# A change to a kernel

A Trainium2 kernel in Tile. Each change is traced through the code before it is run; then its result is given, and at the end why.

## The reference

~~~python
import numpy as np
import jax
import jax.numpy as jnp
def _softmax(x, axis=-1):
    return jax.nn.softmax(x, axis=axis)
def _gelu(x):
    return jax.nn.gelu(x, approximate=True)
def _silu(x):
    return jax.nn.silu(x)
def _sigmoid(x):
    return jax.nn.sigmoid(x)
def _layernorm(x, axis=-1, eps=1e-05):
    m = jnp.mean(x, axis=axis, keepdims=True)
    v = jnp.var(x, axis=axis, keepdims=True)
    return (x - m) / jnp.sqrt(v + eps)
def _scatter_add(tgt, idx, src, axis=0):
    return tgt.at[idx].add(src)
def _segment_sum(src, seg, n):
    return jax.ops.segment_sum(src, seg, n)
kernel_name = 'mk_seq_preln_d1_jaxref_r4_29c9e0'
def setup_inputs(seed: int=0):
    np.random.seed(seed)
    _w = jnp.asarray
    def _L0_attn_setup():
        import jax, jax.numpy as jnp
        import numpy as np
        NUM_HEADS = 16
        def _l2_normalize_complex(z):
            n = jnp.sqrt(jnp.sum(jnp.abs(z) ** 2, axis=-1, keepdims=True))
            return z / n
        key = jax.random.key(seed)
        k1, k2, k3, k4 = jax.random.split(key, 4)
        B, S, D = (4, 1024, 512)
        scale = 1.0 / np.sqrt(D)
        return {'x': jax.random.normal(k1, (B, S, D), dtype=jnp.float32), 'W_q': jax.random.normal(k2, (D, D), dtype=jnp.float32) * scale, 'W_kv': jax.random.normal(k3, (D, D), dtype=jnp.float32) * scale, 'W_o': jax.random.normal(k4, (D, D), dtype=jnp.float32) * scale}
    _L0_attn_in = _L0_attn_setup()
    def _L0_ffn_setup():
        import jax, jax.numpy as jnp
        import numpy as np
        B, S, H, I = (1, 64, 512, 1536)
        def _quantized_matmul(x, w, scale):
            wq = w.astype(jnp.float8_e4m3fn).astype(x.dtype)
            y = jnp.einsum('bsi,io->bso', x, wq)
            return y * scale
        key = jax.random.key(seed)
        ks = jax.random.split(key, 7)
        return {'x': jax.random.normal(ks[0], (B, S, H), dtype=jnp.float32), 'gate_w': jax.random.normal(ks[1], (H, I), dtype=jnp.float32) * 0.02, 'up_w': jax.random.normal(ks[2], (H, I), dtype=jnp.float32) * 0.02, 'down_w': jax.random.normal(ks[3], (I, H), dtype=jnp.float32) * 0.02, 'gate_scale': jax.random.uniform(ks[4], (I,), dtype=jnp.float32, minval=0.5, maxval=1.5), 'up_scale': jax.random.uniform(ks[5], (I,), dtype=jnp.float32, minval=0.5, maxval=1.5), 'down_scale': jax.random.uniform(ks[6], (H,), dtype=jnp.float32, minval=0.5, maxval=1.5)}
    _L0_ffn_in = _L0_ffn_setup()
    _d = {'L0_attn_x': _L0_attn_in['x'], 'L0_attn_W_q': _L0_attn_in['W_q'], 'L0_attn_W_kv': _L0_attn_in['W_kv'], 'L0_attn_W_o': _L0_attn_in['W_o'], 'L0_ffn_gate_w': _L0_ffn_in['gate_w'], 'L0_ffn_up_w': _L0_ffn_in['up_w'], 'L0_ffn_down_w': _L0_ffn_in['down_w'], 'L0_ffn_gate_scale': _L0_ffn_in['gate_scale'], 'L0_ffn_up_scale': _L0_ffn_in['up_scale'], 'L0_ffn_down_scale': _L0_ffn_in['down_scale']}
    _x0 = _d['L0_attn_x']
    _d['L0_attn_x'] = jax.random.normal(jax.random.fold_in(jax.random.key(seed), 1), (4, 512, 512), dtype=_x0.dtype)
    del _x0
    return _d
def reference(L0_attn_x, L0_attn_W_q, L0_attn_W_kv, L0_attn_W_o, L0_ffn_gate_w, L0_ffn_up_w, L0_ffn_down_w, L0_ffn_gate_scale, L0_ffn_up_scale, L0_ffn_down_scale):
    def _L0_attn_ref(x, W_q, W_kv, W_o):
        import jax, jax.numpy as jnp
        import numpy as np
        NUM_HEADS = 16
        def _l2_normalize_complex(z):
            n = jnp.sqrt(jnp.sum(jnp.abs(z) ** 2, axis=-1, keepdims=True))
            return z / n
        B, S, D = x.shape
        H = NUM_HEADS
        hd = D // H
        q = (x @ W_q.T).reshape(B, S, H, hd)
        kv = (x @ W_kv.T).reshape(B, S, H, hd)
        qf = jnp.fft.fft(q, axis=-1)
        kvf = jnp.fft.fft(kv, axis=-1)
        qf = _l2_normalize_complex(qf)
        kvf = _l2_normalize_complex(kvf)
        kvf = jnp.cumsum(kvf, axis=1)
        qv = qf * kvf
        values_hat = jnp.fft.ifft(qv, axis=-1).real.astype(x.dtype)
        values_hat = values_hat.reshape(B, S, D)
        return values_hat @ W_o.T
    def _L0_ffn_ref(x, gate_w, up_w, down_w, gate_scale, up_scale, down_scale):
        import jax, jax.numpy as jnp
        import numpy as np
        B, S, H, I = (1, 64, 512, 1536)
        def _quantized_matmul(x, w, scale):
            wq = w.astype(jnp.float8_e4m3fn).astype(x.dtype)
            y = jnp.einsum('bsi,io->bso', x, wq)
            return y * scale
        gate = jax.nn.silu(_quantized_matmul(x, gate_w, gate_scale))
        up = _quantized_matmul(x, up_w, up_scale)
        fuse = gate * up
        return _quantized_matmul(fuse, down_w, down_scale)
    x = L0_attn_x
    x = x + _L0_attn_ref(_layernorm(x, axis=-1), L0_attn_W_q, L0_attn_W_kv, L0_attn_W_o)
    x = x + _L0_ffn_ref(_layernorm(x, axis=-1), L0_ffn_gate_w, L0_ffn_up_w, L0_ffn_down_w, L0_ffn_gate_scale, L0_ffn_up_scale, L0_ffn_down_scale)
    return x
_drawn_inputs = setup_inputs
def setup_inputs(seed=0):
    import zlib
    import numpy as np
    out = dict(_drawn_inputs(seed))
    spreads = {}
    factors = {}
    for name, (base, spread) in spreads.items():
        noise = np.random.default_rng([zlib.crc32(name.encode()), seed]).standard_normal(out[name].shape)
        drawn = base * np.exp(spread * noise) if base else spread * noise
        out[name] = jnp.asarray(drawn.astype(out[name].dtype))
    for name, factor in factors.items():
        out[name] = (out[name] * factor).astype(out[name].dtype)
    return out
~~~

## The kernel

This version passes the check below.

~~~python
from contextlib import ExitStack
import concourse.bass as bass
import concourse.tile as tile
from concourse import mybir
from concourse._compat import with_exitstack
F32 = mybir.dt.float32
I32 = mybir.dt.int32
AF = mybir.ActivationFunctionType
ALU = mybir.AluOpType
AX = mybir.AxisListType
PSUM = bass.MemoryType.PSUM
P = 128
HD = 32
HK = HD // 2
EPS = 1e-5
E4M3_MIN_NORMAL = 2.0**-6
E4M3_OVERFLOW = 464.0
ROUNDER = 1.5 * 2.0**20
HUGE = 3.0e38
@with_exitstack
def tile_fft_attention_then_fp8_ffn(
    ctx: ExitStack,
    tc: tile.TileContext,
    x: bass.AP,
    w_q: bass.AP,
    w_kv: bass.AP,
    w_oT: bass.AP,
    gate_w: bass.AP,
    up_w: bass.AP,
    down_w: bass.AP,
    gate_scale: bass.AP,
    up_scale: bass.AP,
    down_scale: bass.AP,
    tables: bass.AP,
    out: bass.AP,
):
    nc = tc.nc
    B, S, D = x.shape
    FF = gate_w.shape[1]
    H = D // HD
    KC = D // P
    MC = FF // P
    TC = S // P
    const = ctx.enter_context(tc.tile_pool(name="const", bufs=1))
    work = ctx.enter_context(tc.tile_pool(name="work", bufs=2))
    ps = ctx.enter_context(tc.tile_pool(name="ps", bufs=2, space=PSUM))
    tab = const.tile([P, 5, P], F32, name="tab")
    nc.sync.dma_start(tab, tables)
    fwd, inv, tri, ones, ident = (tab[:, i, :] for i in range(5))
    xt = {}
    def load_x(b, c):
        t = work.tile([P, D], F32, tag="x", name=f"x_{b}_{c}", bufs=3)
        nc.sync.dma_start(t, x[b, c * P : (c + 1) * P, :])
        xt[b, c] = t
    chunks = [(b, c) for b in range(B) for c in range(TC)]
    load_x(*chunks[0])
    wq = const.tile([P, KC, D], F32, name="wq")
    wkv = const.tile([P, KC, D], F32, name="wkv")
    wo = const.tile([P, KC, D], F32, name="wo")
    wg = const.tile([P, KC, FF], F32, name="wg")
    wu = const.tile([P, KC, FF], F32, name="wu")
    wd = const.tile([P, MC, D], F32, name="wd")
    gus = const.tile([P, 2, MC], F32, name="gus")
    dsc = const.tile([P, D], F32, name="dsc")
    nhalf = const.tile([P, 2 * H], F32, name="nhalf")
    nc.gpsimd.memset(nhalf, -0.5)
    setup = tc.tile_pool(name="setup", bufs=3)
    sp = setup.__enter__()
    raw = []
    for i, w in enumerate((w_q, w_kv, w_oT)):
        t = sp.tile([P, KC, D], F32, tag="st", name=f"raw{i}")
        (nc.scalar if i == 1 else nc.sync).dma_start(t, w.rearrange("(k p) n -> p k n", p=P))
        raw.append(t)
    for w, src in ((wg, gate_w), (wu, up_w)):
        for k in range(KC):
            nc.gpsimd.dma_start(w[:, k, :], src[k * P : (k + 1) * P, :])
    for g in range(MC // KC):
        nc.gpsimd.dma_start(
            wd[:, g * KC : (g + 1) * KC, :],
            down_w[g * KC * P : (g + 1) * KC * P, :].rearrange("(k p) n -> p k n", p=P),
        )
    nc.scalar.dma_start(gus[:, 0, :], gate_scale)
    nc.scalar.dma_start(gus[:, 1, :], up_scale)
    nc.scalar.dma_start(dsc, down_scale.partition_broadcast(P))
    for w, r in ((wq, raw[0]), (wkv, raw[1])):
        for i in range(KC):
            pw = ps.tile([P, D], F32, tag="mm", name="pw", bufs=3)
            for j in range(KC):
                nc.tensor.matmul(
                    pw[:, j * P : (j + 1) * P],
                    lhsT=r[:, j, i * P : (i + 1) * P],
                    rhs=fwd,
                    start=True,
                    stop=True,
                )
            nc.scalar.copy(w[:, i, :], pw)
    for j in range(KC):
        pw = ps.tile([P, D], F32, tag="mm", name="pw", bufs=3)
        nc.tensor.matmul(pw, lhsT=inv, rhs=raw[2][:, j, :], start=True, stop=True)
        nc.scalar.copy(wo[:, j, :], pw)
    QN = 512
    def quantize(w):
        t = sp.tile([P, 3, QN], F32, tag="st", name="qt")
        a, m, big = (t[:, i, :] for i in range(3))
        nc.scalar.activation(a, w, AF.Abs)
        nc.gpsimd.tensor_scalar(big, a, E4M3_OVERFLOW, HUGE, ALU.is_gt, ALU.mult)
        nc.vector.tensor_scalar(
            m.bitcast(I32), w.bitcast(I32), 0x7F800000, None, ALU.bitwise_and
        )
        nc.vector.scalar_tensor_tensor(m, m, E4M3_MIN_NORMAL, big, ALU.max, ALU.add)
        nc.vector.scalar_tensor_tensor(a, m, ROUNDER, w, ALU.mult, ALU.add)
        nc.vector.scalar_tensor_tensor(w, m, -ROUNDER, a, ALU.mult, ALU.add)
    to_quantize = [
        w[:, k, n : n + QN] for w in (wg, wu) for k in range(KC) for n in range(0, FF, QN)
    ] + [wd[:, k, :] for k in range(MC)]
    def norm_transpose(src, dst, name):
        st = work.tile([P, 6], F32, tag="st6", name=f"st_{name}")
        nc.vector.bn_stats(st, src)
        mv = work.tile([P, 2], F32, tag="mv", name=f"mv_{name}")
        nc.vector.bn_aggr(mv, st)
        rstd = work.tile([P, 1], F32, tag="rstd", name=f"rstd_{name}")
        nc.gpsimd.tensor_scalar(rstd, mv[:, 1:2], EPS, None, ALU.add)
        nc.gpsimd.tensor_tensor(rstd, rstd, nhalf[:, 0:1], ALU.pow)
        xn = work.tile([P, D], F32, tag="xn", name=f"xn_{name}")
        nc.vector.tensor_scalar(xn, src, mv[:, 0:1], rstd, ALU.subtract, ALU.mult)
        transpose(xn, dst, name)
    def transpose(src, dst, name):
        pt = ps.tile([P, KC, P], F32, tag="tp", name=f"pt_{name}")
        for k in range(KC):
            nc.tensor.transpose(pt[:, k, :], src[:, k * P : (k + 1) * P], ident)
        nc.scalar.copy(dst, pt)
    def heads(t):
        return t.rearrange("p (h f) -> p h f", f=HD)
    yt = {}
    ynT = {}
    def attention(b):
        ynT[b] = work.tile([P, KC, S], F32, tag="ynT", name=f"ynT_{b}")
        before = None
        last = None
        for c in range(TC):
            nm = f"{b}_{c}"
            i = b * TC + c
            if i + 1 < len(chunks):
                load_x(*chunks[i + 1])
            xc = xt.pop((b, c))
            xnT = work.tile([P, KC, P], F32, tag="T", name=f"xnT_{nm}", bufs=3)
            norm_transpose(xc, xnT, f"a{nm}")
            spec = []
            ss = work.tile([P, 2, H], F32, tag="ss", name=f"ss_{nm}")
            for j, w in enumerate((wq, wkv)):
                pq = ps.tile([P, D], F32, tag="mm", name=f"pq{j}_{nm}", bufs=3)
                for k in range(KC):
                    nc.tensor.matmul(
                        pq, lhsT=xnT[:, k, :], rhs=w[:, k, :], start=k == 0, stop=k == KC - 1
                    )
                sq = work.tile([P, D], F32, tag="tmp", name=f"sq{j}_{nm}")
                nc.scalar.activation(sq, pq, AF.Square)
                nc.vector.tensor_reduce(ss[:, j, :], heads(sq), AX.X, ALU.add)
                spec.append(pq)
            rn = work.tile([P, 2, H], F32, tag="rn", name=f"rn_{nm}")
            nc.gpsimd.tensor_tensor(
                rn.rearrange("p a h -> p (a h)"),
                ss.rearrange("p a h -> p (a h)"),
                nhalf,
                ALU.pow,
            )
            qn = work.tile([P, D], F32, tag="qn", name=f"qn_{nm}")
            kn = work.tile([P, D], F32, tag="kn", name=f"kn_{nm}", bufs=3)
            for j, t in enumerate((qn, kn)):
                nc.vector.tensor_tensor(
                    heads(t),
                    heads(spec[j]),
                    rn[:, j, :].unsqueeze(2).to_broadcast([P, H, HD]),
                    ALU.mult,
                )
            yield
            if c == 1:
                before = last
            elif c > 1:
                s = work.tile([P, D], F32, tag="ksum", name=f"ksum_{nm}")
                nc.gpsimd.tensor_tensor(s, before, last, ALU.add)
                before = s
            last = kn
            cum = ps.tile([P, D], F32, tag="mm", name=f"cum_{nm}", bufs=3)
            if c > 0:
                nc.tensor.matmul(cum, lhsT=ones, rhs=before, start=True, stop=False)
            nc.tensor.matmul(cum, lhsT=tri, rhs=kn, start=c == 0, stop=True)
            qv = work.tile([P, D], F32, tag="qv", name=f"qv_{nm}")
            cross = work.tile([P, D], F32, tag="tmp", name=f"cross_{nm}")
            qh, ch, vh, xh = heads(qn), heads(cum), heads(qv), heads(cross)
            nc.vector.tensor_tensor(qv, qn, cum, ALU.mult)
            nc.vector.tensor_tensor(xh[:, :, :HK], qh[:, :, :HK], ch[:, :, HK:], ALU.mult)
            nc.vector.tensor_tensor(xh[:, :, HK:], qh[:, :, HK:], ch[:, :, :HK], ALU.mult)
            nc.gpsimd.tensor_tensor(
                vh[:, :, 1:HK], vh[:, :, 1:HK], vh[:, :, HK + 1 :], ALU.subtract
            )
            nc.gpsimd.tensor_tensor(
                vh[:, :, HK + 1 :], xh[:, :, 1:HK], xh[:, :, HK + 1 :], ALU.add
            )
            yield
            qvT = work.tile([P, KC, P], F32, tag="T", name=f"qvT_{nm}", bufs=3)
            transpose(qv, qvT, f"v{nm}")
            po = ps.tile([P, D], F32, tag="mm", name=f"po_{nm}", bufs=3)
            for k in range(KC):
                nc.tensor.matmul(
                    po, lhsT=qvT[:, k, :], rhs=wo[:, k, :], start=k == 0, stop=k == KC - 1
                )
            y = work.tile([P, D], F32, tag="y", name=f"y_{nm}", bufs=2 * TC)
            nc.vector.tensor_tensor(y, po, xc, ALU.add)
            yt[b, c] = y
            yield
            norm_transpose(y, ynT[b][:, :, c * P : (c + 1) * P], f"f{nm}")
            yield
    def ffn(b):
        yT = ynT.pop(b)
        fused = []
        for m in range(MC):
            pgu = []
            for j, w in enumerate((wg, wu)):
                p = ps.tile([P, S], F32, tag="gu", name=f"gu{j}_{b}_{m}", bufs=3)
                for k in range(KC):
                    nc.tensor.matmul(
                        p,
                        lhsT=w[:, k, m * P : (m + 1) * P],
                        rhs=yT[:, k, :],
                        start=k == 0,
                        stop=k == KC - 1,
                    )
                pgu.append(p)
            g = fp.tile([P, S], F32, tag="g", name=f"g_{b}_{m}", bufs=2)
            nc.scalar.activation(g, pgu[0], AF.Silu, scale=gus[:, 0, m : m + 1])
            f = fp.tile([P, S], F32, tag="f", name=f"f_{b}_{m}", bufs=MC)
            nc.vector.scalar_tensor_tensor(
                f, pgu[1], gus[:, 1, m : m + 1], g, ALU.mult, ALU.mult
            )
            fused.append(f)
            yield
        for c in range(TC):
            pd = ps.tile([P, D], F32, tag="mm", name=f"pd_{b}_{c}", bufs=3)
            for m in range(MC):
                nc.tensor.matmul(
                    pd,
                    lhsT=fused[m][:, c * P : (c + 1) * P],
                    rhs=wd[:, m, :],
                    start=m == 0,
                    stop=m == MC - 1,
                )
            o = fp.tile([P, D], F32, tag="o", name=f"o_{b}_{c}", bufs=2)
            nc.vector.tensor_tensor(o, pd, dsc, ALU.mult)
            nc.gpsimd.tensor_tensor(o, o, yt.pop((b, c)), ALU.add)
            nc.sync.dma_start(out[b, c * P : (c + 1) * P, :], o)
            yield
    steps = 4 * TC
    done = 0
    for n, _ in enumerate(attention(0)):
        upto = len(to_quantize) * (n + 1) // steps
        for w in to_quantize[done:upto]:
            quantize(w)
        done = upto
    setup.__exit__(None, None, None)
    fp = ctx.enter_context(tc.tile_pool(name="ffn", bufs=2))
    for b in range(1, B):
        f = ffn(b - 1)
        for _ in attention(b):
            next(f, None)
        for _ in f:
            pass
    for _ in ffn(B - 1):
        pass
def _tables():
    import numpy as np
    n = np.arange(HD)[:, None]
    k = np.arange(1, HK)[None, :]
    a = 2.0 * np.pi * ((n * k) % HD) / HD
    one, alt = np.ones((HD, 1)), 1.0 - 2.0 * (n % 2)
    rt = 1.0 / np.sqrt(HD)
    fwd = np.concatenate([one * rt, np.cos(a) / 4, alt * rt, np.sin(a) / 4], axis=1)
    inv = np.concatenate([one, np.cos(a), alt, np.sin(a)], axis=1) / HD
    t = np.zeros((P, 5, P), np.float32)
    t[:, 0] = np.kron(np.eye(P // HD), fwd)
    t[:, 1] = np.kron(np.eye(P // HD), inv)
    t[:, 2] = np.triu(np.ones((P, P)))
    t[:, 3] = 1.0
    t[:, 4] = np.eye(P)
    return t
def kernel(**inputs):
    import numpy as np
    import concourse.bacc as bacc
    from concourse.bass_utils import run_bass_kernel_spmd
    def chunked(v):
        return np.ascontiguousarray(np.asarray(v).reshape(-1, P).T)
    given = {k: np.asarray(v) for k, v in inputs.items()}
    sent = {
        "x": given["L0_attn_x"],
        "w_q": given["L0_attn_W_q"],
        "w_kv": given["L0_attn_W_kv"],
        "w_oT": given["L0_attn_W_o"].T,
        "gate_w": given["L0_ffn_gate_w"],
        "up_w": given["L0_ffn_up_w"],
        "down_w": given["L0_ffn_down_w"],
        "gate_scale": chunked(given["L0_ffn_gate_scale"]),
        "up_scale": chunked(given["L0_ffn_up_scale"]),
        "down_scale": given["L0_ffn_down_scale"],
        "tables": _tables(),
    }
    nc = bacc.Bacc("TRN2", target_bir_lowering=False, num_devices=1)
    arrays, args = {}, []
    for name, a in sent.items():
        a = np.ascontiguousarray(a)
        arrays[f"in_{name}"] = a
        args.append(
            nc.dram_tensor(f"in_{name}", a.shape, mybir.dt.from_np(a.dtype), kind="ExternalInput").ap()
        )
    args.append(nc.dram_tensor("out_0", given["L0_attn_x"].shape, F32, kind="ExternalOutput").ap())
    with tile.TileContext(nc) as tc:
        tile_fft_attention_then_fp8_ffn(tc, *args)
    r = run_bass_kernel_spmd(nc, [arrays], core_ids=[0])
    return r.results[0]["out_0"]
~~~

## The check

Each version is built for the chip and then run in the instruction-level simulator with its race detector on. The run must end, and the outputs must be finite and agree with the reference within bounds. A version can fail by a data race, a semaphore race, a deadlock, NaN or inf, wrong values, a read of memory that it has not written, or a refusal by the build. The simulator fills memory that was never written with NaN and refuses most reads of bytes that still belong to an earlier tile. Tile gives a tile its slot at its first write; tiles of one tag take their slots in the order in which the code first writes them, while other ready work may be reordered; a deadlock over slots is found when the kernel is built. The race detector takes semaphore waits and drains, with what follows from them, as order. Queue order serves between TensorE's matmuls and transposes, except in the row-tile case below; on another engine it does not order a compute instruction's write after an earlier compute instruction's read, whatever the distance. It also counts as data races, when nothing orders them, two engines on one PSUM bank and 32-partition quadrant, reads included; two matmuls from different row tiles of one tiling mode into one bank and quadrant; and two Pool instructions in which different Q7 cores both read or both write the same 16 partitions, the cores being counted from each operand's start partition. A wait on an engine's compute instruction covers its earlier compute instructions. Most reads of SBUF or PSUM bytes last written under another tensor's name are refused, padding included.

## Change 1, to the kernel above

~~~diff
--- before.py
+++ after.py
@@ -5,6 +5,7 @@
 from concourse._compat import with_exitstack
 F32 = mybir.dt.float32
 I32 = mybir.dt.int32
+F32R = mybir.dt.float32r
 AF = mybir.ActivationFunctionType
 ALU = mybir.AluOpType
 AX = mybir.AxisListType
@@ -41,50 +42,54 @@
     KC = D // P
     MC = FF // P
     TC = S // P
+    NB = FF // S
     const = ctx.enter_context(tc.tile_pool(name="const", bufs=1))
+    big = ctx.enter_context(tc.tile_pool(name="big", bufs=7))
     work = ctx.enter_context(tc.tile_pool(name="work", bufs=2))
     ps = ctx.enter_context(tc.tile_pool(name="ps", bufs=2, space=PSUM))
+    dram = ctx.enter_context(tc.tile_pool(name="dram", bufs=1, space=bass.MemoryType.DRAM))
+    chunks = [(b, c) for b in range(B) for c in range(TC)]
+    N = len(chunks)
     tab = const.tile([P, 5, P], F32, name="tab")
     nc.sync.dma_start(tab, tables)
     fwd, inv, tri, ones, ident = (tab[:, i, :] for i in range(5))
     xt = {}
-    def load_x(b, c):
-        t = work.tile([P, D], F32, tag="x", name=f"x_{b}_{c}", bufs=3)
+    def load_x(i):
+        b, c = chunks[i]
+        t = work.tile([P, D], F32, tag="x", name=f"x_{b}_{c}", bufs=4)
         nc.sync.dma_start(t, x[b, c * P : (c + 1) * P, :])
-        xt[b, c] = t
-    chunks = [(b, c) for b in range(B) for c in range(TC)]
-    load_x(*chunks[0])
-    wq = const.tile([P, KC, D], F32, name="wq")
-    wkv = const.tile([P, KC, D], F32, name="wkv")
-    wo = const.tile([P, KC, D], F32, name="wo")
-    wg = const.tile([P, KC, FF], F32, name="wg")
-    wu = const.tile([P, KC, FF], F32, name="wu")
-    wd = const.tile([P, MC, D], F32, name="wd")
+        xt[i] = t
+    def big_tile(name, dtype=F32):
+        return big.tile([P, KC, D], dtype, tag="big", name=name)
+    load_x(0)
+    raw = []
+    for i, w in enumerate((w_q, w_kv, w_oT)):
+        t = big_tile(f"raw{i}")
+        (nc.scalar if i == 1 else nc.sync).dma_start(t, w.rearrange("(k p) n -> p k n", p=P))
+        raw.append(t)
+        if i == 1:
+            load_x(1)
     gus = const.tile([P, 2, MC], F32, name="gus")
     dsc = const.tile([P, D], F32, name="dsc")
-    nhalf = const.tile([P, 2 * H], F32, name="nhalf")
-    nc.gpsimd.memset(nhalf, -0.5)
-    setup = tc.tile_pool(name="setup", bufs=3)
-    sp = setup.__enter__()
-    raw = []
-    for i, w in enumerate((w_q, w_kv, w_oT)):
-        t = sp.tile([P, KC, D], F32, tag="st", name=f"raw{i}")
-        (nc.scalar if i == 1 else nc.sync).dma_start(t, w.rearrange("(k p) n -> p k n", p=P))
-        raw.append(t)
-    for w, src in ((wg, gate_w), (wu, up_w)):
-        for k in range(KC):
-            nc.gpsimd.dma_start(w[:, k, :], src[k * P : (k + 1) * P, :])
-    for g in range(MC // KC):
-        nc.gpsimd.dma_start(
-            wd[:, g * KC : (g + 1) * KC, :],
-            down_w[g * KC * P : (g + 1) * KC * P, :].rearrange("(k p) n -> p k n", p=P),
-        )
     nc.scalar.dma_start(gus[:, 0, :], gate_scale)
     nc.scalar.dma_start(gus[:, 1, :], up_scale)
     nc.scalar.dma_start(dsc, down_scale.partition_broadcast(P))
+    nhalf = const.tile([P, 2 * H], F32, name="nhalf")
+    nc.gpsimd.memset(nhalf, -0.5)
+    tri_r = const.tile([P, P], F32R, name="tri_r")
+    ones_r = const.tile([P, P], F32R, name="ones_r")
+    nc.vector.tensor_copy(tri_r, tri)
+    nc.vector.tensor_copy(ones_r, ones)
+    wg = const.tile([P, KC, FF], F32R, name="wg")
+    wu = const.tile([P, KC, FF], F32R, name="wu")
+    wd = const.tile([P, MC, D], F32R, name="wd")
+    y_all = dram.tile([B, TC, P, D], F32, name="y_all")
+    wq = big_tile("wq")
+    wkv = big_tile("wkv")
+    wo = big_tile("wo")
     for w, r in ((wq, raw[0]), (wkv, raw[1])):
         for i in range(KC):
-            pw = ps.tile([P, D], F32, tag="mm", name="pw", bufs=3)
+            pw = ps.tile([P, D], F32, tag="acc", name="pw", bufs=4)
             for j in range(KC):
                 nc.tensor.matmul(
                     pw[:, j * P : (j + 1) * P],
@@ -94,26 +99,44 @@
                     stop=True,
                 )
             nc.scalar.copy(w[:, i, :], pw)
-    for j in range(KC):
-        pw = ps.tile([P, D], F32, tag="mm", name="pw", bufs=3)
-        nc.tensor.matmul(pw, lhsT=inv, rhs=raw[2][:, j, :], start=True, stop=True)
-        nc.scalar.copy(wo[:, j, :], pw)
-    QN = 512
-    def quantize(w):
-        t = sp.tile([P, 3, QN], F32, tag="st", name="qt")
-        a, m, big = (t[:, i, :] for i in range(3))
+    def fold_wo():
+        for j in range(KC):
+            pw = ps.tile([P, D], F32, tag="acc", name="pw", bufs=4)
+            nc.tensor.matmul(pw, lhsT=inv, rhs=raw[2][:, j, :], start=True, stop=True)
+            nc.scalar.copy(wo[:, j, :], pw)
+    QN = 1024
+    def load_block(w, n):
+        t = big_tile("rawf")
+        if w is down_w:
+            src = w[n * KC * P : (n + 1) * KC * P, :]
+        else:
+            src = w[:, n * D : (n + 1) * D]
+        nc.sync.dma_start(t, src.rearrange("(k p) n -> p k n", p=P))
+        return t
+    def quantize(dst, w):
+        h = QN // D
+        a, m = (work.tile([P, h, D], F32, tag="qt", name=f"qt{i}", bufs=3) for i in range(2))
         nc.scalar.activation(a, w, AF.Abs)
-        nc.gpsimd.tensor_scalar(big, a, E4M3_OVERFLOW, HUGE, ALU.is_gt, ALU.mult)
+        nc.gpsimd.tensor_scalar(a, a, -E4M3_OVERFLOW, HUGE, ALU.add, ALU.mult)
         nc.vector.tensor_scalar(
             m.bitcast(I32), w.bitcast(I32), 0x7F800000, None, ALU.bitwise_and
         )
-        nc.vector.scalar_tensor_tensor(m, m, E4M3_MIN_NORMAL, big, ALU.max, ALU.add)
+        nc.vector.scalar_tensor_tensor(m, a, E4M3_MIN_NORMAL, m, ALU.max, ALU.max)
         nc.vector.scalar_tensor_tensor(a, m, ROUNDER, w, ALU.mult, ALU.add)
-        nc.vector.scalar_tensor_tensor(w, m, -ROUNDER, a, ALU.mult, ALU.add)
-    to_quantize = [
-        w[:, k, n : n + QN] for w in (wg, wu) for k in range(KC) for n in range(0, FF, QN)
-    ] + [wd[:, k, :] for k in range(MC)]
-    def norm_transpose(src, dst, name):
+        nc.vector.scalar_tensor_tensor(dst, m, -ROUNDER, a, ALU.mult, ALU.add)
+    def quantizing():
+        h = QN // D
+        for n in range(NB):
+            for dst, src in ((wg, gate_w), (wu, up_w), (wd, down_w)):
+                t = load_block(src, n)
+                for k in range(0, KC, h):
+                    if src is down_w:
+                        to = dst[:, n * KC + k : n * KC + k + h, :]
+                    else:
+                        to = dst[:, k : k + h, n * D : (n + 1) * D]
+                    quantize(to, t[:, k : k + h, :])
+                    yield
+    def norm_transpose(src, name):
         st = work.tile([P, 6], F32, tag="st6", name=f"st_{name}")
         nc.vector.bn_stats(st, src)
         mv = work.tile([P, 2], F32, tag="mv", name=f"mv_{name}")
@@ -123,150 +146,189 @@
         nc.gpsimd.tensor_tensor(rstd, rstd, nhalf[:, 0:1], ALU.pow)
         xn = work.tile([P, D], F32, tag="xn", name=f"xn_{name}")
         nc.vector.tensor_scalar(xn, src, mv[:, 0:1], rstd, ALU.subtract, ALU.mult)
-        transpose(xn, dst, name)
-    def transpose(src, dst, name):
+        return transpose(xn, name)
+    def transpose(src, name):
         pt = ps.tile([P, KC, P], F32, tag="tp", name=f"pt_{name}")
         for k in range(KC):
             nc.tensor.transpose(pt[:, k, :], src[:, k * P : (k + 1) * P], ident)
-        nc.scalar.copy(dst, pt)
+        return pt
     def heads(t):
         return t.rearrange("p (h f) -> p h f", f=HD)
-    yt = {}
-    ynT = {}
-    def attention(b):
-        ynT[b] = work.tile([P, KC, S], F32, tag="ynT", name=f"ynT_{b}")
-        before = None
-        last = None
-        for c in range(TC):
-            nm = f"{b}_{c}"
-            i = b * TC + c
-            if i + 1 < len(chunks):
-                load_x(*chunks[i + 1])
-            xc = xt.pop((b, c))
-            xnT = work.tile([P, KC, P], F32, tag="T", name=f"xnT_{nm}", bufs=3)
-            norm_transpose(xc, xnT, f"a{nm}")
-            spec = []
-            ss = work.tile([P, 2, H], F32, tag="ss", name=f"ss_{nm}")
-            for j, w in enumerate((wq, wkv)):
-                pq = ps.tile([P, D], F32, tag="mm", name=f"pq{j}_{nm}", bufs=3)
-                for k in range(KC):
-                    nc.tensor.matmul(
-                        pq, lhsT=xnT[:, k, :], rhs=w[:, k, :], start=k == 0, stop=k == KC - 1
-                    )
-                sq = work.tile([P, D], F32, tag="tmp", name=f"sq{j}_{nm}")
-                nc.scalar.activation(sq, pq, AF.Square)
-                nc.vector.tensor_reduce(ss[:, j, :], heads(sq), AX.X, ALU.add)
-                spec.append(pq)
-            rn = work.tile([P, 2, H], F32, tag="rn", name=f"rn_{nm}")
-            nc.gpsimd.tensor_tensor(
-                rn.rearrange("p a h -> p (a h)"),
-                ss.rearrange("p a h -> p (a h)"),
-                nhalf,
-                ALU.pow,
-            )
-            qn = work.tile([P, D], F32, tag="qn", name=f"qn_{nm}")
-            kn = work.tile([P, D], F32, tag="kn", name=f"kn_{nm}", bufs=3)
-            for j, t in enumerate((qn, kn)):
-                nc.vector.tensor_tensor(
-                    heads(t),
-                    heads(spec[j]),
-                    rn[:, j, :].unsqueeze(2).to_broadcast([P, H, HD]),
-                    ALU.mult,
-                )
-            yield
-            if c == 1:
-                before = last
-            elif c > 1:
-                s = work.tile([P, D], F32, tag="ksum", name=f"ksum_{nm}")
-                nc.gpsimd.tensor_tensor(s, before, last, ALU.add)
-                before = s
-            last = kn
-            cum = ps.tile([P, D], F32, tag="mm", name=f"cum_{nm}", bufs=3)
-            if c > 0:
-                nc.tensor.matmul(cum, lhsT=ones, rhs=before, start=True, stop=False)
-            nc.tensor.matmul(cum, lhsT=tri, rhs=kn, start=c == 0, stop=True)
-            qv = work.tile([P, D], F32, tag="qv", name=f"qv_{nm}")
-            cross = work.tile([P, D], F32, tag="tmp", name=f"cross_{nm}")
-            qh, ch, vh, xh = heads(qn), heads(cum), heads(qv), heads(cross)
-            nc.vector.tensor_tensor(qv, qn, cum, ALU.mult)
-            nc.vector.tensor_tensor(xh[:, :, :HK], qh[:, :, :HK], ch[:, :, HK:], ALU.mult)
-            nc.vector.tensor_tensor(xh[:, :, HK:], qh[:, :, HK:], ch[:, :, :HK], ALU.mult)
-            nc.gpsimd.tensor_tensor(
-                vh[:, :, 1:HK], vh[:, :, 1:HK], vh[:, :, HK + 1 :], ALU.subtract
-            )
-            nc.gpsimd.tensor_tensor(
-                vh[:, :, HK + 1 :], xh[:, :, 1:HK], xh[:, :, HK + 1 :], ALU.add
-            )
-            yield
-            qvT = work.tile([P, KC, P], F32, tag="T", name=f"qvT_{nm}", bufs=3)
-            transpose(qv, qvT, f"v{nm}")
-            po = ps.tile([P, D], F32, tag="mm", name=f"po_{nm}", bufs=3)
+    def halves(v, hi, lo):
+        nc.scalar.copy(hi, v)
+        nc.vector.tensor_tensor(lo, v, hi.bitcast(F32), ALU.subtract)
+    qns, kns, qvs = {}, {}, {}
+    def spectra(i):
+        b, c = chunks[i]
+        nm = f"{b}_{c}"
+        if i + 2 < N:
+            load_x(i + 2)
+        xnT = work.tile([P, KC, P], F32, tag="T", name=f"xnT_{nm}", bufs=3)
+        nc.scalar.copy(xnT, norm_transpose(xt[i], f"a{nm}"))
+        spec = []
+        ss = work.tile([P, 2, H], F32, tag="ss", name=f"ss_{nm}")
+        for j, w in enumerate((wq, wkv)):
+            pq = ps.tile([P, D], F32, tag="acc", name=f"pq{j}_{nm}", bufs=4)
             for k in range(KC):
                 nc.tensor.matmul(
-                    po, lhsT=qvT[:, k, :], rhs=wo[:, k, :], start=k == 0, stop=k == KC - 1
+                    pq, lhsT=xnT[:, k, :], rhs=w[:, k, :], start=k == 0, stop=k == KC - 1
                 )
-            y = work.tile([P, D], F32, tag="y", name=f"y_{nm}", bufs=2 * TC)
-            nc.vector.tensor_tensor(y, po, xc, ALU.add)
-            yt[b, c] = y
-            yield
-            norm_transpose(y, ynT[b][:, :, c * P : (c + 1) * P], f"f{nm}")
-            yield
-    def ffn(b):
-        yT = ynT.pop(b)
-        fused = []
-        for m in range(MC):
-            pgu = []
-            for j, w in enumerate((wg, wu)):
-                p = ps.tile([P, S], F32, tag="gu", name=f"gu{j}_{b}_{m}", bufs=3)
-                for k in range(KC):
-                    nc.tensor.matmul(
-                        p,
-                        lhsT=w[:, k, m * P : (m + 1) * P],
-                        rhs=yT[:, k, :],
-                        start=k == 0,
-                        stop=k == KC - 1,
-                    )
-                pgu.append(p)
-            g = fp.tile([P, S], F32, tag="g", name=f"g_{b}_{m}", bufs=2)
-            nc.scalar.activation(g, pgu[0], AF.Silu, scale=gus[:, 0, m : m + 1])
-            f = fp.tile([P, S], F32, tag="f", name=f"f_{b}_{m}", bufs=MC)
-            nc.vector.scalar_tensor_tensor(
-                f, pgu[1], gus[:, 1, m : m + 1], g, ALU.mult, ALU.mult
+            sq = work.tile([P, D], F32, tag="tmp", name=f"sq{j}_{nm}")
+            nc.scalar.activation(sq, pq, AF.Square)
+            nc.vector.tensor_reduce(ss[:, j, :], heads(sq), AX.X, ALU.add)
+            spec.append(pq)
+        rn = work.tile([P, 2, H], F32, tag="rn", name=f"rn_{nm}")
+        nc.gpsimd.tensor_tensor(
+            rn.rearrange("p a h -> p (a h)"),
+            ss.rearrange("p a h -> p (a h)"),
+            nhalf,
+            ALU.pow,
+        )
+        qn = work.tile([P, D], F32, tag="qn", name=f"qn_{nm}")
+        kn = work.tile([P, D], F32, tag="kn", name=f"kn_{nm}")
+        for j, t in ((1, kn), (0, qn)):
+            nc.vector.tensor_tensor(
+                heads(t),
+                heads(spec[j]),
+                rn[:, j, :].unsqueeze(2).to_broadcast([P, H, HD]),
+                ALU.mult,
             )
-            fused.append(f)
-            yield
+        kh = work.tile([P, D], F32R, tag="kh", name=f"kh_{nm}")
+        kl = work.tile([P, D], F32R, tag="kl", name=f"kl_{nm}")
+        halves(kn, kh, kl)
+        qns[i] = qn
+        kns[i] = (kn, kh, kl)
+    before = {}
+    def products(i):
+        b, c = chunks[i]
+        nm = f"{b}_{c}"
+        cum = ps.tile([P, D], F32, tag="b", name=f"cum_{nm}")
+        parts = [(tri_r, v) for v in kns[i][1:]]
+        if c > 0:
+            parts = [(ones_r, v) for v in before[i][1:]] + parts
+        for n, (w, v) in enumerate(parts):
+            nc.tensor.matmul(cum, lhsT=w, rhs=v, start=n == 0, stop=n == len(parts) - 1)
+        if c == 0:
+            before[i + 1] = kns[i]
+        elif c + 1 < TC:
+            s = work.tile([P, D], F32, tag="ksum", name=f"ksum_{nm}")
+            nc.gpsimd.tensor_tensor(s, before[i][0], kns[i][0], ALU.add)
+            sh = work.tile([P, D], F32R, tag="sh", name=f"sh_{nm}")
+            sl = work.tile([P, D], F32R, tag="sl", name=f"sl_{nm}")
+            halves(s, sh, sl)
+            before[i + 1] = (s, sh, sl)
+        qn = qns.pop(i)
+        qv = work.tile([P, D], F32, tag="qv", name=f"qv_{nm}")
+        cross = work.tile([P, D], F32, tag="tmp", name=f"cross_{nm}")
+        qh, ch, vh, xh = heads(qn), heads(cum), heads(qv), heads(cross)
+        nc.vector.tensor_tensor(qv, qn, cum, ALU.mult)
+        nc.vector.tensor_tensor(xh[:, :, :HK], qh[:, :, :HK], ch[:, :, HK:], ALU.mult)
+        nc.vector.tensor_tensor(xh[:, :, HK:], qh[:, :, HK:], ch[:, :, :HK], ALU.mult)
+        nc.gpsimd.tensor_tensor(
+            vh[:, :, 1:HK], vh[:, :, 1:HK], vh[:, :, HK + 1 :], ALU.subtract
+        )
+        nc.gpsimd.tensor_tensor(
+            vh[:, :, HK + 1 :], xh[:, :, 1:HK], xh[:, :, HK + 1 :], ALU.add
+        )
+        qvs[i] = qv
+    def project(i):
+        b, c = chunks[i]
+        nm = f"{b}_{c}"
+        qvT = work.tile([P, KC, P], F32, tag="T", name=f"qvT_{nm}", bufs=3)
+        nc.scalar.copy(qvT, transpose(qvs.pop(i), f"v{nm}"))
+        po = ps.tile([P, D], F32, tag="b", name=f"po_{nm}")
+        for k in range(KC):
+            nc.tensor.matmul(
+                po, lhsT=qvT[:, k, :], rhs=wo[:, k, :], start=k == 0, stop=k == KC - 1
+            )
+        y = work.tile([P, D], F32, tag="y", name=f"y_{nm}")
+        nc.vector.tensor_tensor(y, po, xt.pop(i), ALU.add)
+        nc.sync.dma_start(y_all[b, c], y)
+    ys, yhs, yls = {}, {}, {}
+    def load_y(b):
+        ys[b] = big_tile(f"ys_{b}")
+        nc.sync.dma_start(ys[b], y_all[b].rearrange("c p d -> p c d"))
+    def norm_y(b, c):
+        if c == 0:
+            yhs[b] = big_tile(f"yh_{b}", F32R)
+            yls[b] = big_tile(f"yl_{b}", F32R)
+        pt = norm_transpose(ys[b][:, c, :], f"f{b}_{c}")
+        s = slice(c * P, (c + 1) * P)
+        halves(pt, yhs[b][:, :, s], yls[b][:, :, s])
+    def ffn(b, between):
+        yh, yl = yhs.pop(b), yls.pop(b)
+        y = ys.pop(b)
+        fused = {}
+        pd = []
+        for m in range(MC + 1):
+            if m < MC:
+                pgu = []
+                for j, w in enumerate((wg, wu)):
+                    p = ps.tile([P, S], F32, tag="b", name=f"gu{j}_{b}_{m}")
+                    for k in range(KC):
+                        for v in (yh, yl):
+                            nc.tensor.matmul(
+                                p,
+                                lhsT=w[:, k, m * P : (m + 1) * P],
+                                rhs=v[:, k, :],
+                                start=k == 0 and v is yh,
+                                stop=k == KC - 1 and v is yl,
+                            )
+                    pgu.append(p)
+                g = work.tile([P, S], F32, tag="tmp", name=f"g_{b}_{m}")
+                nc.scalar.activation(g, pgu[0], AF.Silu, scale=gus[:, 0, m : m + 1])
+                f = work.tile([P, S], F32, tag="qn", name=f"f_{b}_{m}")
+                nc.vector.scalar_tensor_tensor(
+                    f, pgu[1], gus[:, 1, m : m + 1], g, ALU.mult, ALU.mult
+                )
+                fh = work.tile([P, S], F32R, tag="kh", name=f"fh_{b}_{m}")
+                fl = work.tile([P, S], F32R, tag="kl", name=f"fl_{b}_{m}")
+                halves(f, fh, fl)
+                fused[m] = (fh, fl)
+            if m > 0:
+                for c in range(TC):
+                    if m == 1:
+                        pd.append(ps.tile([P, D], F32, tag="acc", name=f"pd_{b}_{c}", bufs=4))
+                    for v in fused[m - 1]:
+                        nc.tensor.matmul(
+                            pd[c],
+                            lhsT=v[:, c * P : (c + 1) * P],
+                            rhs=wd[:, m - 1, :],
+                            start=m == 1 and v is fused[m - 1][0],
+                            stop=m == MC and v is fused[m - 1][1],
+                        )
+            between(m)
         for c in range(TC):
-            pd = ps.tile([P, D], F32, tag="mm", name=f"pd_{b}_{c}", bufs=3)
-            for m in range(MC):
-                nc.tensor.matmul(
-                    pd,
-                    lhsT=fused[m][:, c * P : (c + 1) * P],
-                    rhs=wd[:, m, :],
-                    start=m == 0,
-                    stop=m == MC - 1,
-                )
-            o = fp.tile([P, D], F32, tag="o", name=f"o_{b}_{c}", bufs=2)
-            nc.vector.tensor_tensor(o, pd, dsc, ALU.mult)
-            nc.gpsimd.tensor_tensor(o, o, yt.pop((b, c)), ALU.add)
+            o = work.tile([P, D], F32, tag="qv", name=f"o_{b}_{c}")
+            nc.vector.tensor_tensor(o, pd[c], dsc, ALU.mult)
+            nc.gpsimd.tensor_tensor(o, o, y[:, c, :], ALU.add)
             nc.sync.dma_start(out[b, c * P : (c + 1) * P, :], o)
-            yield
-    steps = 4 * TC
-    done = 0
-    for n, _ in enumerate(attention(0)):
-        upto = len(to_quantize) * (n + 1) // steps
-        for w in to_quantize[done:upto]:
-            quantize(w)
-        done = upto
-    setup.__exit__(None, None, None)
-    fp = ctx.enter_context(tc.tile_pool(name="ffn", bufs=2))
-    for b in range(1, B):
-        f = ffn(b - 1)
-        for _ in attention(b):
-            next(f, None)
-        for _ in f:
-            pass
-    for _ in ffn(B - 1):
+    quants = quantizing()
+    for i in range(N + 2):
+        if i < N:
+            spectra(i)
+        if i == 0:
+            fold_wo()
+        if i >= 2:
+            project(i - 2)
+        if 1 <= i <= N:
+            products(i - 1)
+        next(quants, None)
+        if i == N - 3:
+            load_y(0)
+        if i >= N - 2:
+            norm_y(0, i - N + 2)
+    for _ in quants:
         pass
+    for b in range(B):
+        def between(m, b=b):
+            if b + 1 < B:
+                if m == 2:
+                    load_y(b + 1)
+                if m >= MC - TC:
+                    if m - MC + TC < TC:
+                        norm_y(b + 1, m - MC + TC)
+        ffn(b, between)
 def _tables():
     import numpy as np
     n = np.arange(HD)[:, None]
~~~

### Trace

1. The diff in order, with S = D = 512, FF = 1536, KC = 4, MC = 12, TC = 4, B = 4, N = 16, NB = 3.
 - `F32R` is added. New pools are `big` (7 slots of 8192 B) and `dram`, which holds `y_all`.
 - `load_x` takes a flat index and tag `x` gets 4 slots. The raw weights and wq/wkv/wo move into tag `big`.
 - `tri_r`, `ones_r`, wg, wu and wd become F32R.
 - `quantize` reads a raw block and writes another tile. Tag `qt` has 3 slots of 4096 B, and the overflow arithmetic changes.
 - Attention is split into `spectra`, `products` and `project`, with hi/lo splits through `halves`. `kn` goes from 3 slots to 2.
 - PSUM tags are now `acc` 4, `b` 2 and `tp` 2.
 - y goes out to DRAM and back. The FFN accumulates four `pd` tiles across all m.

2. Space. Const: 2560 + 96 + 2048 + 128 + 512 + 512 + 3·24576 = 79584 B. Big: 7·8192 = 57344 B. Work: x 8192, qt 12288, T 6144, and eleven two-slot 2048 B tags (xn, tmp, qn, kn, kh, kl, ksum, sh, sl, qv, y) at 45056, plus small tags 3·64 + 2·256 = 704, giving 72384. The total is 209312 B. The Trainium skill's SBUF page gives about 208 KiB, so about 3,500 B remain. PSUM is 4 + 2 + 2 = 8 banks, each tile exactly 2048 B. Both fit.

3. Does `big` run out? First writes go raw0, raw1, raw2, wq, wkv, then wo in `fold_wo()`, then the first rawf as the seventh. Block 2 at i=2 takes a raw slot already read. Each block has k = 0 and 2, so nine blocks give 18 yields, and i = 0..17 calls `next` 18 times. At i=14 the live set is wq, wkv, wo, rawf, ys_0, yh_0, yl_0, exactly seven, and the preceding rawf was last read at i=13. The block at i=16 takes what the block of i=14 freed. In the FFN ys/yh/yl for b and b+1 make six. With slots taken from the free pool no cycle forms.

4. Does `kn` with two slots lock? For c=0, `before[i + 1] = kns[i]`, and its last reads are in `products(i+1)` in trip i+2. There `spectra(i+2)` comes earlier and wants a third kn. Trip 2: kn_2 waits for kn_0. The freeing work is `cum` of chunk 1 (tag b, after po_0), the Pool add into ksum, and the matmuls on kh_0/kl_0. None reads kn_2, and the tag `tmp` tiles of spectra(2) are written and read before kn_2 is needed. Other ready work may go ahead, so this costs a stall only. The same holds for x: at trip i, x_{i+2} waits for the add in `project(i-2)`, which does not need x_{i+2}.

5. The other tags. `acc`: pq0 and pq1 of a chunk are freed by the products with rn. In the FFN the four pd tiles are held from m=1 to the output and nothing else wants acc. `fh`/`fl`: those of m are read at m+1 after the pair of m+1 is written, so two are live. At m+2 the older one is free. `tp` is consumed by copies at once. `b`: gu0 and gu1 are read by Silu and by the Vector product, then reused in order.

6. PSUM sharing. `halves(pt, ...)` has ScalarE read pt and VectorE read pt. The VectorE op also reads `hi`, which the ScalarE copy writes, so the wait on that data separates the two reads of the bank. It has one PSUM tensor input, which the PSUM page allows. The accumulation groups: `start=k == 0 and v is yh` is true once per gu bank, and `m == 1 and v is fused[m - 1][0]` once per pd bank. Each group owns its bank, so no flag clears another group.

7. Are the float32r operands legal? cum uses tri_r/ones_r with kh/kl or, for ones_r, sh/sl, gu uses wg/wu with yh/yl, and pd uses fh/fl with wd. Both sides are F32R each time, all written by ScalarE or VectorE with an F32R output. No DMA writes an F32R tile, so the casting rule for such DMAs does not arise. Quantized weights have few significant bits, and the hi/lo pair keeps activation precision.

8. Indices and the DRAM round trip. Chunk 0 of batch 0 is stored in trip 2, chunk 3 in trip 5. `load_y(0)` is at trip 13, later batches after all projects. All of `y_all[b]` is written before its load, and Tile tracks that dependency. wg gets rows k and columns n·512. wd gets chunks n·4+k. For n=2, k=2 that is 10:12, inside 12.

9. The quantizer's values. Before, `big` was `is_gt` times HUGE, so 0 or 3e38, always finite. Now `nc.gpsimd.tensor_scalar(a, a, -E4M3_OVERFLOW, HUGE, ALU.add, ALU.mult)` runs on |w|. The weights are normal · 0.02, so |w| is about 0.02 and at most about 0.1. The add gives about -463.98, and times 3.0e38 gives -1.39e41. The largest fp32 magnitude is 3.4e38, so every element of `a` is stored as -inf.

10. Does it reach the output? `scalar_tensor_tensor(m, a, E4M3_MIN_NORMAL, m, ALU.max, ALU.max)` gives max(-inf, 2^-6) = 2^-6, then the max with the exponent part of w. m is finite. The next op overwrites `a` with m·ROUNDER + w, finite too, and the rounding equals the old one. So the final values would be right, yet a written tile holds -inf on every one of the 18 quantize calls, on every schedule.

11. Weighing. Slots, banks, orders, operands and indices close. The tight places, kn with two slots and seven big tiles, resolve by reordering and by reads already done. What remains is the certain overflow to -inf in the first `quantize`. The outputs stay finite, so the result turns on whether an infinity in an intermediate is refused. The check counts NaN or inf among failures without saying it looks at outputs only. The forecast leans narrowly to a stop in that first `quantize`, with a pass as the close alternative.

Verdict before the run: it produces NaN or inf (chance of passing: 45 in 100).

### Result

The version produced NaN or inf.

~~~text
NonfiniteError: qt0_206 has 131072 nonfinite elements, 100%
~~~

## Trying a fix

Step 9 found this fault. The message's `qt0_206` is a first `qt` tile, `a` in `quantize`; its 131072 nonfinite elements are 128 partitions times `QN` = 1024, hence 100%. The Pool line must supply a finite 0 or `HUGE`, preserving the threshold for the two maxima.

~~~diff
--- before.py
+++ after.py
@@ -118,5 +118,5 @@
         a, m = (work.tile([P, h, D], F32, tag="qt", name=f"qt{i}", bufs=3) for i in range(2))
         nc.scalar.activation(a, w, AF.Abs)
-        nc.gpsimd.tensor_scalar(a, a, -E4M3_OVERFLOW, HUGE, ALU.add, ALU.mult)
+        nc.gpsimd.tensor_scalar(a, a, E4M3_OVERFLOW, HUGE, ALU.is_gt, ALU.mult)
         nc.vector.tensor_scalar(
             m.bitcast(I32), w.bitcast(I32), 0x7F800000, None, ALU.bitwise_and
~~~

The comparison gives 0 or 1, so the product is 0 or 3.0e38, both finite. For these weights the two maxima then give the same `m` as step 10, and the in-place write and tile sizes stay. No slot or byte is added. The remaining risk is a later fault that the first stop hid, such as a race or the float32r precision of `cum` and the FFN; a pass is the likelier result. Chance of passing: 85 in 100.

The patched version passed the check.

The pass confirms that the patched line removes the infinity and that no other fault stops this check; the patched version was not run on a chip. The patch cures the fault and adds no order. It gives up the change's `ALU.add` form of one line. "must supply a finite 0 or `HUGE`" is too narrow: a finite negative value would do for these weights, so a smaller constant than `HUGE` was another place.

## Why change 1 failed

The deciding rule comes from the message: a nonfinite intermediate tile can be refused even where the output would stay finite. HUGE stood in the first kernel too. There `ALU.is_gt` turned the first operand into 0 or 1, and that comparison kept the product within fp32's range.

On a chip: not run, so what a Pool multiply that overflows writes there, and what a Vector `max` does with -inf, stay open.

The trace in hindsight. The forecast was right, though only narrowly on the side of a stop. Step 9 decided it, and step 10's reading of the later values fits fp32 arithmetic. The recounts agree: 79584 + 57344 + 72384 = 209312 B, about 3,500 B below the limit of about 208 KiB, and nine blocks with two yields each make 18 `quantize` calls. The result settles step 11's doubt, which was a guess about the checker. The patched version keeps the two-slot `kn` tag and the seven `big` slots and passed, so the conclusion of steps 3 and 4, that neither tag locks, is borne out.

To carry over. When an edit changes the value that is multiplied by a near-maximal constant, as where a comparison becomes a plain difference, multiply the largest magnitude that the value takes on the run's inputs by that constant and compare it with fp32's range. This checker refuses an infinite intermediate even if a later max drops it.
